# A change to a kernel

A Trainium2 kernel in raw Bass. Each change is traced through the code before it is run; then its result is given, and at the end why.

## The inputs

From the reference program:

~~~python
kernel_name = 'mk_gnn_resnorm_d1_gnn_r8_07de26'
~~~

The reference program's inputs, by name, type and shape:

~~~text
x: float32 [12500, 64]
src: int32 [400000]
dst: int32 [400000]
L0_gnn_w_lin: float32 [64, 64]
L0_gnn_b_lin: float32 [64]
L0_gnn_enc_in_w: float32 [64, 192]
L0_gnn_enc_in_b: float32 [192]
L0_gnn_enc_out_w: float32 [64, 64]
L0_gnn_enc_out_b: float32 [64]
L0_gnn_enc_ff_w: float32 [64, 64]
L0_gnn_enc_ff_b: float32 [64]
L0_gnn_pma_lin_w: float32 [64, 64]
L0_gnn_pma_lin_b: float32 [64]
L0_gnn_pma_seed: float32 [1, 64]
L0_gnn_pma_in_w: float32 [64, 192]
L0_gnn_pma_in_b: float32 [192]
L0_gnn_pma_out_w: float32 [64, 64]
L0_gnn_pma_out_b: float32 [64]
L0_gnn_pma_ff_w: float32 [64, 64]
L0_gnn_pma_ff_b: float32 [64]
L0_gnn_dec_in_w: float32 [64, 192]
L0_gnn_dec_in_b: float32 [192]
L0_gnn_dec_out_w: float32 [64, 64]
L0_gnn_dec_out_b: float32 [64]
L0_gnn_dec_ff_w: float32 [64, 64]
L0_gnn_dec_ff_b: float32 [64]
~~~

## The kernel

This version passes the check below. Parts that the changes do not touch are left out, as marked.

~~~python
from contextlib import ExitStack
import concourse.bass as bass
from concourse import mybir
ALU = mybir.AluOpType
ACT = mybir.ActivationFunctionType
F32 = mybir.dt.float32
I32 = mybir.dt.int32
BF16 = mybir.dt.bfloat16
AX_X = mybir.AxisListType.X
P = 128
D = 64
DEG = 32
QUADS = P // DEG
OCT = 8
PAIRS = OCT // 2
OCTS_PER_IT = P // (QUADS * OCT)
RING = 8
# ... lines 18 to 20 left out
SAMPLES = 1250
SAMPLE_TILES = 10
ROW = 3 * D
# ... lines 24 to 29 stand in the diff
L_NORM = 3
L_ATTEND = 4
# ... lines 32 to 44 left out
AT_SEARCH = -6
AT_STRETCH = -8
AT_SHIFT = -4
AT_ROWS = -15
class Step:
    def __init__(self, group, at, octets):
        self.group, self.at, self.looped, self.octets = group, at, not isinstance(group, int), octets
# ... lines 52 to 54 left out
    def batch(self, lag):
        return self.group * (PERIOD // 2) + (self.at - lag) // 2
    def iteration(self, lag):
# ... lines 58 to 63 stand in the diff
        return self.looped or 0 <= self.at - lag < self.octets
    def has_batch(self, lag):
        return (self.at - lag) % 2 == 0 and (self.looped or 0 <= self.at - lag < self.octets)
    def has_iteration(self, lag):
        return (self.at - lag) % 4 == 0 and (self.looped or 0 <= self.at - lag < self.octets)
def wait(eng, sem, count):
    if isinstance(count, int) and count <= 0:
        return
    eng.wait_ge(sem, count)
def wait_apart(eng, sem, count, passed):
    if isinstance(count, int) and count <= 0:
        return
    eng.wait_ge(sem, count)
    if not isinstance(count, int):
        eng.sem_inc(passed, 1)
def gnn_kernel(nc, a, out):
    x, src, dst = a["x"], a["src"], a["dst"]
    w = {k[len("L0_gnn_"):]: v for k, v in a.items() if k.startswith("L0_gnn_")}
    N, E = x.shape[0], src.shape[0]
    ITS = -(-N // P)
    NPAD = ITS * P
# ... lines 85 to 90 stand in the diff
    assert x.shape[1] == D and SAMPLES * STRIDE == E and STRIDE % DEG == 0 and WIN < 512 and ITS % 2 == 0
    SAMPLE_ROWS = SAMPLES // SAMPLE_TILES
    assert (SAMPLES - 1) // 16 * 16 == SAMPLES - 2 and ITS - (CHUNKS - 1) * CHUNK == 2 and CHUNKS > STAGED
# ... lines 94 to 99 stand in the diff
        return min(max(-(-N // QUADS) - octet * OCT, 0), OCT)
    LOOP_FROM = L_Y + 1
    GROUPS = (OCTETS - LOOP_FROM) // PERIOD - 1
    LOOP_TO = LOOP_FROM + PERIOD * GROUPS
    END = OCTETS + L_Y
    EARLY = (LOOP_TO - 1 - L_Y) // OCTS_PER_IT + 1
    NORM_PARTS = 7
    PARTS = [(EARLY * i // NORM_PARTS, EARLY * (i + 1) // NORM_PARTS) for i in range(NORM_PARTS)] + [(EARLY, ITS)]
    assert LOOP_TO + 1 + 2 * NORM_PARTS < END
    with ExitStack() as ctx:
        def sb(name, shape, dt=F32):
            return ctx.enter_context(nc.sbuf_tensor(name, shape, dt))
        def sem(name):
            return ctx.enter_context(nc.semaphore(name))
        win_table = nc.dram_tensor("win_table", (SAMPLES, 2 * WIN), I32).ap()
        table = nc.dram_tensor("node_table", (N, ROW), F32).ap()
        gathered = sb("gathered", [P, RING, OCT * ROW])
        probs_diag = sb("probs_diag", [P, 2, 2 * OCT, P])
        qT = sb("qT", [P, 4, 512])
        hT = sb("hT", [P, RING, 512])
        h_apart = sb("h_apart", [P, 2, PAIRS, QUADS, 2, DEG])
        h2 = sb("h2", [P, 2, 512])
        xb = sb("xb", [P, 2, 512])
# ... lines 123 to 129 stand in the diff
        share = sb("share", [P, 16])
        idx = sb("idx", [P, 4, DEG], I32)
        count_turned = sb("count_turned", [P, DEG])
        count_slot = sb("count_slot", [P, ITS * DEG])
        rows = sb("rows", [P, ITS, D])
# ... lines 135 to 141 left out
        pool_part = sb("pool_part", [P, 512])
# ... lines 143 to 152 left out
        ident = sb("ident", [P, P])
# ... lines 154 to 157 left out
        iota_j = sb("iota_j", [P, DEG])
# ... lines 159 to 162 left out
        wtab = sb("wtab", [P, ROW])
# ... lines 164 to 181 left out
        samples = sb("samples", [P, SAMPLES])
        sample_i = sb("sample_i", [SAMPLE_ROWS, SAMPLE_TILES], I32)
# ... lines 184 to 196 stand in the diff
        below_bits = sb("below_bits", [P, BITS], I32)
        bit_of = sb("bit_of", [P, BITS], I32)
        count = sb("count", [P, 2, 1])
# ... lines 200 to 205 stand in the diff
        ps_slots = ps_scores.rearrange("p o (t j) -> p o t j", j=DEG)
        ps_iota = ps[:, B_S, 256:256 + DEG]
# ... lines 208 to 211 left out
        ps_samples = psf[:, 5 * 512:5 * 512 + SAMPLES]
# ... lines 213 to 215 left out
        w_tab = sem("w_tab")
        w_tab_pe = sem("w_tab_pe")
        samples_in = sem("samples_in")
        samples_ps = sem("samples_ps")
        samples_sb = sem("samples_sb")
        table_in = sem("table_in")
        out_done = sem("out_done")
        pool_cst = sem("pool_cst")
        pool_zero = sem("pool_zero")
        dve_zero = sem("dve_zero")
        parts_zero = sem("parts_zero")
        dve_chain = sem("dve_chain")
        prep = sem("prep")
# ... lines 229 to 233 left out
        x_turned = sem("x_turned")
        x_copied = sem("x_copied")
# ... lines 236 to 245 stand in the diff
        shifted = sem("shifted")
        count_ok = sem("count_ok")
        counts_read = sem("counts_read")
        g_in = [sem(f"g_in{i}") for i in range(RING)]
        idx_ready = sem("idx_ready")
# ... lines 251 to 299 left out
        ln_inv = sem("ln_inv")
        ln_shifted = sem("ln_shifted")
# ... lines 302 to 307 stand in the diff
            with eng.Fori(0, GROUPS) as group:
                for k in range(PERIOD):
                    body(Step(group, LOOP_FROM + k, OCTETS))
# ... lines 311 to 313 left out
        def vec(name, lo=0, hi=D):
# ... lines 315 to 347 left out
        POOL_CONSTS = 4
        X_PARTS = [(0, 12), (12, 32), (32, 52), (52, 76), (76, FULL)]
        def part_of(m):
            return sum(1 for lo, _ in X_PARTS if lo <= m) - 1 if m < FULL else len(X_PARTS)
        def by_partition(t):
            return t[0:FULL * P].rearrange("(p m) d -> p m d", m=FULL)
        @block.sync
        def _(sp):
            sp.dma_start(sample_i[:, :], dst.rearrange("(p k n) -> p k n", k=SAMPLE_TILES, n=STRIDE)[:, :, 0],
                         allow_slow_non_contiguous=True).then_inc(samples_in, 16)
            sp.wait_ge(dve_zero, 1)
            sp.dma_start(rows[0:LAST, FULL, :], x[N - LAST:N, :]).then_inc(x_in[len(X_PARTS)], 16)
            for i, (lo, hi) in enumerate(X_PARTS):
# ... lines 361 to 380 stand in the diff
                             bass.AP(tensor=edges.tensor, offset=0, ap=[[STRIDE, whole], [1, WIN]])
                             ).then_inc(table_in, 16)
                sp.dma_start(win_table[whole:SAMPLES, c * WIN:(c + 1) * WIN],
# ... lines 384 to 386 left out
            for part, (lo, end) in enumerate(PARTS):
                sp.wait_ge(normed, part + 1)
                hi = min(end, ITS - 1)
                sp.dma_start(by_partition(out)[:, lo:hi, :], rows[:, lo:hi, :]).then_inc(out_done, 16)
                stores += 1
                if end == ITS:
                    sp.dma_start(out[N - LAST:N, :], rows[0:LAST, ITS - 1, :]).then_inc(out_done, 16)
# ... lines 394 to 396 left out
        def _(pool):
            nc.gpsimd.iota(node_i[:, 0:FULL], [[1, FULL]], 0, QUADS * FULL).then_inc(pool_cst, 1)
            nc.gpsimd.iota(node_i[:, FULL:ITS], [[1, 1]], FULL * P, QUADS).then_inc(pool_cst, 1)
            nc.gpsimd.iota(iota_ji[:, :], [[1, DEG]], 0, 0).then_inc(pool_cst, 1)
            nc.gpsimd.memset(ident[:, :], 0.0).then_inc(pool_zero, 1)
            pool.wait_ge(pool_zero, 1)
            def one_where_zero(view, pattern, base, mult=1):
                nc.gpsimd.affine_select(out=view, in_=view, compare_op=ALU.not_equal, fill=1.0, base=base,
                                        pattern=pattern, channel_multiplier=mult).then_inc(pool_cst, 1)
            one_where_zero(ident[:, :], [[-1, P]], 0)
            def gather_windows(u, buffer, at):
                wait_apart(pool, win_idx_ready, u - (DIRECT - 1), pool_passed)
                pool.indirect_dma_start(
                    out=windows[:, buffer, 0:2 * WIN], out_offset=None, in_=win_table,
                    in_offset=bass.IndirectOffsetOnAxis(ap=win_idx[:, at:at + 1], axis=0)).then_inc(win_in[buffer], 16)
            def gather_direct(u):
# ... lines 413 to 433 stand in the diff
                        pool.wait_ge(table_in, 64)
                    at = s.slot(AT_STRETCH, PERIOD) // OCTS_PER_IT
                    gather_windows(s.iteration(AT_STRETCH), at % 2, at)
# ... lines 437 to 442 stand in the diff
                        out=gathered[:, s.slot(0, RING), t * ROW:(t + 1) * ROW], out_offset=None, in_=table,
                        in_offset=bass.IndirectOffsetOnAxis(
                            ap=idx[:, first // DEG, first % DEG + t:first % DEG + t + 1], axis=0),
                    ).then_inc(g_in[s.slot(0, RING)], 16)
# ... lines 447 to 500 stand in the diff
            pe.transpose(ps[0:D, 3, 3 * D:4 * D], d_in[:, 2 * D:3 * D], ident[0:D, 0:D]).then_inc(prep_pe, 1)
            pe.matmul(ps[0:D, 4, 0:1], p_in[:, 0:D], c_("seed"), start=True, stop=True).then_inc(prep_pe, 1)
            pe.matmul(ps[0:D, 4, 1:2], wraw[:, 0:D], c_("b_lin"), start=True, stop=True).then_inc(prep_pe, 1)
            pe.matmul(ps[0:D, 4, 2:3], wraw[:, 2 * D:3 * D], c_("b_lin"), start=True, stop=True).then_inc(prep_pe, 1)
            pe.wait_ge(prep, 1)
            pe.matmul(ps[:, 6, D:D + 1], both(wkT2_), c_("bq1"), start=True, stop=True).then_inc(prep_pe, 1)
            pe.matmul(ps[:, 6, 3 * D:3 * D + 1], both(wo2), c_("bv1"), start=True, stop=True).then_inc(prep_pe, 1)
            pe.matmul(ps[:, 6, 3 * D + 1:3 * D + 2], both(wkT2), c_("qs"), start=True, stop=True).then_inc(prep_pe, 1)
            pe.matmul(ps[:, 6, 3 * D + 2:3 * D + 3], both(wide), c_("bk2"), start=True, stop=True).then_inc(prep_pe, 1)
# ... lines 510 to 512 left out
                      ).then_inc(prep_pe, 1)
            pe.matmul(ps[0:D, 7, 0:D], wv23[:, 0, :], mats["p_out"][:, :], start=True, stop=True).then_inc(prep_pe, 1)
# ... lines 515 to 520 stand in the diff
                    mm = pe.transpose(ps[:, bank, p * P:(p + 1) * P],
                                      gathered[:, s.slot(0, RING), lo:lo + 2 * ROW - 2:3], ident[:, :])
                return mm
            def step(s):
                if s.has(L_ATTEND):
# ... lines 526 to 528 left out
                    for p in range(PAIRS):
                        for h in range(2):
                            lo = (2 * p + h) * ROW + 2
                            mm = pe.matmul(ps[D * h:D * h + D, B_AV, p * P:(p + 1) * P],
# ... lines 533 to 546 left out
                if s.has(L_BACK):
# ... lines 548 to 552 left out
                    for p in range(PAIRS):
                        mm = pe.transpose(ps[:, B_HX, p * P:(p + 1) * P],
                                          xp[:, s.slot(L_BACK, 2), p * P:(p + 1) * P], ident[:, :])
                    mm.then_inc(back_ps, 1)
                    c = s.slot(L_BACK, OCTS_PER_IT)
                    if c == 0:
                        wait(pe, s2_sb, s.iteration(L_BACK))
                    for p in range(PAIRS):
                        mm = pe.matmul(ps_seed[DEG * c:DEG * c + DEG, :], seed_u[:, 6 - 2 * p:38 - 2 * p],
                                       xp[:, s.slot(L_BACK, 2), p * P:(p + 1) * P],
                                       start=(p == 0), stop=(p == PAIRS - 1))
                    mm.then_inc(seed_ps, 1)
# ... lines 565 to 572 stand in the diff
                    wait(pe, h2_sb, s.octet(L_FF - 1))
                    pe.matmul(ps[:, B_FF, :], ff_diag[:, :], h2[:, s.slot(L_FF, 2), :], start=True, stop=True
# ... lines 575 to 581 left out
                if s.has_iteration(L_POOL):
                    wait(pe, weights2_ok, s.iteration(L_POOL) + 1)
                    wait(pe, y_ok, s.iteration(L_POOL))
                    wait(pe, back_sb, s.octet(L_POOL - OCTS_PER_IT))
                    for c in range(OCTS_PER_IT):
                        mm = pe.matmul(ps[DEG * c:DEG * c + DEG, B_POOL, :],
# ... lines 588 to 594 left out
                if s.has_iteration(L_OUT):
                    if s.has_iteration(L_WEIGHTS):
                        wait(pe, weights2_ok, s.iteration(L_WEIGHTS) + 1)
# ... lines 598 to 602 left out
                if s.has_batch(L_SCORES):
                    wait(pe, p_norm, s.batch(L_SCORES))
                    wait(pe, q_sb, s.octet(L_SCORES - 2))
                    wait_apart(pe, h_parted, s.octet(L_SCORES - 2) * 2, pe_passed)
                    if s.has_iteration(L_SCORES):
                        m = s.iteration(L_SCORES)
                        wait_apart(pe, count_ok, m + 1, pe_passed)
                        par = s.slot(L_SCORES, RING) // OCTS_PER_IT
                        pe.matmul(ps_counts[:, 0:QUADS], fold, count_quad[:, par, :], start=True, stop=True)
                        pe.matmul(ps_counts[:, QUADS:QUADS + 1], pool_perm, count[:, par, :], start=True, stop=True)
                    for o in range(2):
                        for p in range(PAIRS):
                            for q in range(QUADS):
                                lo = p * P + DEG * q
                                mm = pe.matmul(
# ... lines 618 to 621 left out
                    mm.then_inc(s_ps, 1)
            def fin_op(s, lag, ready, out_, lhs, rhs):
                wait_apart(pe, ready, s.iteration(lag) + 1, pe_passed)
                if rhs is ident:
                    mm = pe.transpose(out_, lhs[:, :], rhs[0:lhs.shape[0], 0:lhs.shape[0]])
                else:
                    mm = pe.matmul(out_, lhs[:, :], rhs[:, :], start=True, stop=True)
                mm.then_inc(fin_ps, 1)
            steps(pe, step)
        @block.scalar
        def _(act):
            def copy(o, i):
# ... lines 634 to 654 stand in the diff
                    nc.scalar.activation(hid1[:, :], ps_fin[0:D, :], ACT.Identity, bias=c_("b1")).then_inc(hid1_ok, 1)
                if s.has_iteration(L_OUT):
                    wait(act, fin_ps, s.iteration(L_OUT) * 6 + 4)
                    nc.scalar.activation(hid2[:, :], ps_fin[0:D, :], ACT.Identity, bias=c_("b3")).then_inc(hid2_ok, 1)
                if s.has_iteration(L_SEED_T):
                    wait(act, s2_diff, s.iteration(L_SEED_T) + 1)
                    nc.scalar.activation(scores2[:, :], scores2[:, :], ACT.Exp).then_inc(p2_exp, 1)
                if s.has_iteration(L_DEC1):
                    wait(act, fin_ps, s.iteration(L_DEC1) * 6 + 1)
                    copy(pooledT[:, :], ps_fin[0:D, :]).then_inc(pooledT_ok, 1)
# ... lines 665 to 668 left out
                if s.has(0):
# ... lines 670 to 679 left out
                    wait(act, h2_sb, s.octet(RING - 1))
                    copy(hT[:, s.slot(0, RING), :], ps[:, B_HX, :]).then_inc(h_sb, 1)
# ... lines 682 to 686 left out
                if s.has_batch(L_SOFTMAX):
                    wait(act, s_diff, s.batch(L_SOFTMAX) + 1)
# ... lines 689 to 695 stand in the diff
                                     ).then_inc(ln_std, 1)
            steps(act, step)
            deviation(EARLY, ITS, 2)
        @block.vector
        def _(dve):
            V = nc.vector
            chained = [0]
            def link(ins):
                chained[0] += 1
                ins.then_inc(dve_chain, 1)
                dve.wait_ge(dve_chain, chained[0])
# ... lines 707 to 720 stand in the diff
                                       float(-(QUADS * DEG - 1) * FULL * q), None, ALU.add)
            link(last)
            for q in range(QUADS):
                last = V.tensor_scalar(node_f[DEG * q:DEG * q + DEG, FULL:ITS], node_i[DEG * q:DEG * q + DEG, FULL:ITS],
# ... lines 725 to 733 left out
            def weights_done(ins, n):
                ins.then_inc(w_tab, 1)
                dve.wait_ge(w_tab, n)
            dve.wait_ge(w_first, 16 * len(FIRST_LOADS))
            V.tensor_copy(wtab[:, 1:ROW:3], wlin[:, :])
            dve.wait_ge(w_tab_pe, 2)
            V.tensor_copy(wlinT, ps[0:D, 3, 0:D])
            V.tensor_copy(wkT2_[:, 1, :], ps[0:D, 3, D:2 * D])
            weights_done(V.tensor_copy(wkT2_[:, 0, :], ps[0:D, 3, D:2 * D]), 1)
            dve.wait_ge(w_tab_pe, 4)
            for i in range(2):
# ... lines 745 to 765 stand in the diff
                dve.wait_ge(sampled, count)
            def rows_of(u, at):
                count_rows(u, at, u + 1)
                V.tensor_scalar(win_idx[:, at:at + 1], win_row[:, at:at + 1], -1.0, None, ALU.add).then_inc(win_idx_ready, 1)
            def elements_of(u):
                count_rows(u, u % 2, u + 1)
                V.tensor_scalar(win_first[:, u:u + 1], win_row[:, u % 2:u % 2 + 1], -1.0, float(STRIDE), ALU.add, ALU.mult
                                ).then_inc(win_first_ok, 1)
# ... lines 774 to 787 stand in the diff
                V.tensor_scalar(flags[1][:, :], dst_win, node, None, ALU.is_lt, ALU.add, accum_out=below[:, :]
                                ).then_inc(found, 1)
                V.tensor_scalar(flags[2][:, :], dst_win, node, None, ALU.is_le, ALU.add, accum_out=upto[:, :]
                                ).then_inc(found, 1)
                dve.wait_ge(found, u * 2 + 2)
                V.tensor_copy(below_i[:, :], below[:, :]).then_inc(found_int, 1)
                V.tensor_scalar(count[:, h, :], upto[:, :], below[:, :], float(DEG), ALU.subtract, ALU.min
                                ).then_inc(found_int, 1)
                dve.wait_ge(found_int, u * 2 + 2)
                V.tensor_tensor(below_bits[:, :], below_i[:, :].broadcast_to((P, BITS)), bit_of[:, :], ALU.bitwise_and
                                ).then_inc(bits_ok, 1)
                V.tensor_scalar(count_quad[:, h, :], quad_of[:, :], count[:, h, :], None, ALU.mult).then_inc(count_ok, 1)
                V.transpose(count_turned[:, :], count[:, h, :].broadcast_to((P, DEG))).then_inc(bits_ok, 1)
                wait_apart(dve, bits_ok, u * 2 + 2, dve_passed)
                V.tensor_copy(count_slot[:, bass.ds(u * DEG, DEG)], count_turned[:, :])
            def shift(u, buffer, bits):
                src_win = windows[:, buffer, WIN:2 * WIN + DEG]
                for b in bits:
                    far = min((1 << b) - 1, WIN - (1 << b)) + DEG
                    V.copy_predicated(src_win[:, 0:far], below_bits[:, b:b + 1].broadcast_to((P, far)),
                                      src_win[:, 1 << b:(1 << b) + far]).then_inc(shifted, 1)
                    wait_apart(dve, shifted, u * BITS + (BITS - b), dve_passed)
            def index_of(buffer, at):
# ... lines 811 to 844 stand in the diff
                V.tensor_copy(t, mats["enc_out"][:, :])
            for i in range(2):
# ... lines 847 to 862 left out
            link(V.tensor_tensor(c_("b1"), c_("b1"), c_("seed"), ALU.add))
            for t, n in ((ff_diag, P), (mats["p_ff"], D), (mats["d_ff"], D)):
# ... lines 865 to 873 stand in the diff
                if s.has_batch(L_SOFTMAX):
                    n = s.batch(L_SOFTMAX)
                    dve.wait_ge(s_ps, n + 1)
                    V.tensor_tensor(
                        empty[:, :].rearrange("p (o t j) -> p o t j", o=2, j=DEG),
                        ps_iota.unsqueeze(1).unsqueeze(1).broadcast_to((P, 2, OCT, DEG)),
                        count_slot[:, bass.ds(n * 16, 16)].rearrange("p (o t) -> p o t", o=2).unsqueeze(3).broadcast_to(
                            (P, 2, OCT, DEG)), ALU.is_ge).then_inc(mask_ok, 1)
# ... lines 882 to 938 left out
                part = -1 if s.looped else s.at - (LOOP_TO + 1)
                if part == 0:
                    moments(0, EARLY, 0)
                part = part // 2 - 1 if part % 2 == 0 and part // 2 <= NORM_PARTS else -1
# ... lines 943 to 990 left out
                if s.has_iteration(L_POOL):
                    m = s.iteration(L_POOL)
                    dve.wait_ge(pool_ps, m + 1)
                    V.tensor_tensor(pool_part[:, :].rearrange("p (t d) -> p t d", d=D),
                                    ps[:, B_POOL, :].rearrange("p (t d) -> p t d", d=D),
                                    tile_of[:, :].unsqueeze(2).broadcast_to((P, OCT, D)), ALU.mult
                                    ).then_inc(pool_own, 1)
                    dve.wait_ge(pool_own, m + 1)
                    wait(dve, fin_ps, m * 6 - 5 if s.looped or m > 0 else 0)
                    V.tensor_reduce(pooled[:, :], pool_part[:, :].rearrange("p (t d) -> p d t", d=D), AX_X, ALU.add
                                    ).then_inc(pooled_ok, 1)
# ... lines 1002 to 1017 stand in the diff
                for q in range(first, last):
                    lo = DEG * q
                    V.transpose(probs_diag[lo:lo + DEG, s.slot(L_NORM, 4) // 2, :, lo:lo + DEG],
                                pr[lo:lo + DEG, :].rearrange("p (t j) -> p t j", j=DEG)).then_inc(p_diag, 1)
            def out_rows(s):
                m = s.iteration(L_OUT)
                if s.has_iteration(L_WEIGHTS):
                    dve.wait_ge(seedT_ps, s.iteration(L_WEIGHTS) + 1)
# ... lines 1026 to 1044 left out
            def moments(lo, hi, before):
                dve.wait_ge(stats_ok, hi)
                mean, half, var = (lnv[:, i, lo:hi] for i in range(3))
# ... lines 1048 to 1057 left out
            def by_row(part, i):
                lo, hi = PARTS[part]
                return lnv[:, i, lo:hi].unsqueeze(2).broadcast_to((P, hi - lo, D))
            def norm_shift(part):
                lo, hi = PARTS[part]
                if lo in (0, EARLY):
                    first, last = (0, EARLY) if lo == 0 else (EARLY, ITS)
# ... lines 1065 to 1068 left out
            def norm_scale(part):
                lo, hi = PARTS[part]
# ... lines 1071 to 1092 left out
~~~

## The check

Each version is built for the chip and then run in the instruction-level simulator with its race detector on. The run must end, and the outputs must be finite and agree with the reference within bounds. A version can fail by a data race, a semaphore race, a deadlock, NaN or inf, wrong values, a read of memory that it has not written, or a refusal by the build. The simulator fills memory that was never written with NaN and refuses most reads of bytes that still belong to an earlier tile.

## Change 1, to the kernel above

~~~diff
--- before.py
+++ after.py
@@ -24,6 +24,8 @@
 CHUNK = 4
 STAGED = 16
 DIRECT = 4
+FILLED = 3
+DIRECT_BUFFER = (0, 1, 2, 0)
 PERIOD = 16
 L_SCORES = 1
 L_SOFTMAX = 2
@@ -58,6 +60,8 @@
         return self.group * (PERIOD // 4) + (self.at - lag) // 4
     def round(self, lag):
         return self.group * (PERIOD // RING) + (self.at - lag) // RING
+    def period(self, lag):
+        return self.group + (self.at - lag) // PERIOD
     def slot(self, lag, n):
         return (self.at - lag) % n
     def has(self, lag):
@@ -85,6 +89,7 @@
     LAST = N - (ITS - 1) * P
     FULL = ITS - 1
     CHUNKS = -(-ITS // CHUNK)
+    FILLS = 2 * FILLED
     OCTETS = -(-N // (QUADS * OCT))
     STRIDE = E // SAMPLES
     WIN = STRIDE + DEG
@@ -94,6 +99,20 @@
     assert STAGED * CHUNK * ROW == RING * OCT * ROW
     BITS = 9
     SHIFTS = 6
+    FILL_AFTER = (13, 16, 19, 22)
+    ITEMS = [item for c in range(CHUNKS)
+             for item in [("chunk", c)] + [("fill", f) for f, at in enumerate(FILL_AFTER) if at == c]]
+    AHEAD = len(ITEMS)
+    ITEMS += [("fill", f) for f in range(len(FILL_AFTER), FILLS)]
+    def pairs_in(i):
+        kind, n = ITEMS[i]
+        return (min((n + 1) * CHUNK, ITS) - n * CHUNK) // 2 if kind == "chunk" else CHUNK // 2
+    def place_of(i):
+        kind, n = ITEMS[i]
+        return n if kind == "fill" or n < STAGED else STAGED // 2 + (n - STAGED) % (STAGED // 2)
+    def kept_from(i):
+        kind, n = ITEMS[i]
+        return n if kind == "fill" else n - STAGED // 2 if n >= STAGED else None
     def tiles_of(octet):
         if not isinstance(octet, int):
             return OCT
@@ -123,7 +142,7 @@
         xp = sb("xp", [P, 2, 512])
         xp_rows = sb("xp_rows", [P, RING, 512])
         empty = sb("empty", [P, 512])
-        consts = sb("consts", [P, 512])
+        consts = sb("consts", [P, 2 * P])
         probs = sb("probs", [P, 2, 512])
         top = sb("top", [P, 16])
         total = sb("total", [P, 16])
@@ -184,13 +203,13 @@
         sample_f = sb("sample_f", [SAMPLE_ROWS, SAMPLE_TILES])
         sample_diag = xp_rows[0:SAMPLE_ROWS, :, :].rearrange("p s n -> p (s n)")[
             :, 24 * D:24 * D + SAMPLES].rearrange("p (k r) -> p k r", k=SAMPLE_TILES)
-        ones = sb("ones", [SAMPLE_ROWS, P])
-        flags = [sb(f"flags{i}", [P, n]) for i, n in enumerate((SAMPLES, WIN, WIN))]
+        ones = pool_part[0:SAMPLE_ROWS, 0:P]
+        flags = [sb(f"flags{i}", [P, n], BF16) for i, n in enumerate((SAMPLES, WIN, WIN))]
         win_row = sb("win_row", [P, 4])
         win_idx = sb("win_idx", [P, 4], I32)
         win_first = sb("win_first", [P, DIRECT])
         win_elem = sb("win_elem", [P, DIRECT], I32)
-        windows = sb("windows", [P, 2, 2 * WIN + DEG], I32)
+        windows = sb("windows", [P, 3, 2 * WIN + DEG], I32)
         below = sb("below", [P, 1])
         below_i = sb("below_i", [P, 1], I32)
         upto = sb("upto", [P, 1])
@@ -200,6 +219,7 @@
         count_quad = sb("count_quad", [P, 2, QUADS])
         staged = gathered[:, :, :].rearrange("p s n -> p (s n)").rearrange("p (c n) -> p c n", c=STAGED)
         turned = qT[:, 0:2, 0:2 * P]
+        x_slots = hT[:, RING // 2:RING, :].rearrange("p s n -> p (s n)")
         ps = ctx.enter_context(nc.psum_tensor("ps", [P, 8, 512], F32))
         B_Q, B_HX, B_S, B_AV, B_FF, B_POOL, B_SEED = 0, 1, 2, 4, 5, 6, 7
         ps_scores = ps[:, B_S:B_S + 2, :].rearrange("p o n -> p (o n)").rearrange("p (o n) -> p o n", o=2)[:, :, 0:256]
@@ -236,10 +256,11 @@
         tab_ps = sem("tab_ps")
         tab_even = sem("tab_even")
         tab_odd = sem("tab_odd")
-        tab_out = [sem(f"tab_out{i}") for i in range(-(-CHUNKS // 8))]
+        tab_out = [sem(f"tab_out{i}") for i in range(-(-CHUNKS // 4))]
+        x_got = [sem(f"x_got{i}") for i in range(FILLS)]
         samples_read = sem("samples_read")
         x_in = [sem(f"x_in{i}") for i in range(6)]
-        win_in = [sem(f"win_in{i}") for i in range(2)]
+        win_in = [sem(f"win_in{i}") for i in range(3)]
         found = sem("found")
         found_int = sem("found_int")
         bits_ok = sem("bits_ok")
@@ -302,6 +323,9 @@
         normed = sem("normed")
         pe_passed, pool_passed, dve_passed = sem("pe_passed"), sem("pool_passed"), sem("dve_passed")
         block = ctx.enter_context(nc.Block())
+        def gathers_of(s, lag, tiles):
+            first = 1 if s.slot(lag, RING) < FILLED else 0
+            return s.round(lag) * (16 * OCT) + (16 * tiles - 16 * OCT * first)
         def steps(eng, body):
             for t in range(LOOP_FROM):
                 body(Step(0, t, OCTETS))
@@ -361,20 +385,20 @@
                 sp.dma_start(rows[:, lo:hi, :], by_partition(x)[:, lo:hi, :]).then_inc(x_in[i], 16)
             sp.wait_ge(dve_zero, 2)
             later = WEIGHT_LOADS + DIAG_LOADS
-            for c in range(CHUNKS):
-                for d_, s_ in later[c::CHUNKS]:
+            for i, (kind, c) in enumerate(ITEMS):
+                if kind == "fill":
+                    continue
+                for d_, s_ in later[c:12 * len(later):12] if c < 12 else []:
                     sp.dma_start(d_, s_).then_inc(w_in, 16)
-                sp.wait_ge(tab_even, c + 1)
-                sp.wait_ge(tab_odd, c + 1)
+                sp.wait_ge(tab_even, i + 1)
+                sp.wait_ge(tab_odd, i + 1)
+                chunk = staged[:, place_of(i), :]
                 if c < CHUNKS - 1:
                     sp.dma_start(by_partition(table)[:, c * CHUNK:(c + 1) * CHUNK, :],
-                                 staged[:, c % STAGED, :].rearrange("p (m n) -> p m n", m=CHUNK)
-                                 ).then_inc(tab_out[c // 8], 16)
+                                 chunk.rearrange("p (m n) -> p m n", m=CHUNK)).then_inc(tab_out[c // 4], 16)
                 else:
-                    sp.dma_start(by_partition(table)[:, FULL - 1, :], staged[:, c % STAGED, 0:ROW]
-                                 ).then_inc(tab_out[c // 8], 16)
-                    sp.dma_start(table[N - LAST:N, :], staged[0:LAST, c % STAGED, ROW:2 * ROW]
-                                 ).then_inc(tab_out[c // 8], 16)
+                    sp.dma_start(by_partition(table)[:, FULL - 1, :], chunk[:, 0:ROW]).then_inc(tab_out[c // 4], 16)
+                    sp.dma_start(table[N - LAST:N, :], chunk[0:LAST, ROW:2 * ROW]).then_inc(tab_out[c // 4], 16)
             whole = (SAMPLES - 1) // 16 * 16
             for c, edges in enumerate((dst, src)):
                 sp.dma_start(win_table[0:whole, c * WIN:(c + 1) * WIN],
@@ -413,21 +437,27 @@
                 pool.wait_ge(win_elem_ready, u + 1)
                 for c, edges in enumerate((dst, src)):
                     pool.indirect_dma_start(
-                        out=windows[:, u % 2, c * WIN:(c + 1) * WIN], out_offset=None,
+                        out=windows[:, DIRECT_BUFFER[u], c * WIN:(c + 1) * WIN], out_offset=None,
                         in_=edges.rearrange("(n o) -> n o", o=1),
-                        in_offset=bass.IndirectOffsetOnAxis(ap=win_elem[:, u:u + 1], axis=0)).then_inc(win_in[u % 2], 16)
-            for u in range(2):
+                        in_offset=bass.IndirectOffsetOnAxis(ap=win_elem[:, u:u + 1], axis=0)).then_inc(win_in[DIRECT_BUFFER[u]], 16)
+            nc.gpsimd.memset(probs_diag[:, :, :, :], 0.0).then_inc(parts_zero, 1)
+            nc.gpsimd.memset(h_apart[:, :, :, :, :, :], 0.0).then_inc(parts_zero, 1)
+            for u in range(3):
                 gather_direct(u)
+            pool.wait_ge(idx_ready, 1)
+            for t in range(FILLED * OCT):
+                pool.indirect_dma_start(
+                    out=x_slots[:, t * D:(t + 1) * D], out_offset=None, in_=x,
+                    in_offset=bass.IndirectOffsetOnAxis(ap=idx[:, 0, t:t + 1], axis=0)).then_inc(x_got[t // CHUNK], 16)
             for i in range(len(tab_out)):
-                stored = 2 if i == len(tab_out) - 1 else 8
+                stored = 2 if i == len(tab_out) - 1 else 4
                 pool.wait_ge(tab_out[i], 16 * stored)
             def step(s):
                 if not s.has(0):
                     return
-                if not s.looped and s.at in (0, 12 + AT_STRETCH):
-                    u = 2 + (s.at > 0)
-                    pool.wait_ge(idx_ready, u - 1)
-                    gather_direct(u)
+                if not s.looped and s.at == 12 + AT_STRETCH:
+                    pool.wait_ge(idx_ready, 2)
+                    gather_direct(3)
                 if s.has_iteration(AT_STRETCH) and (s.looped or s.at >= 16 + AT_STRETCH):
                     wait_apart(pool, idx_ready, s.iteration(AT_STRETCH) - 1, pool_passed)
                     if not s.looped and s.at == 16 + AT_STRETCH:
@@ -437,6 +467,8 @@
                 wait_apart(pool, av_ps, s.octet(RING - 1), pool_passed)
                 if s.has_iteration(0):
                     wait_apart(pool, idx_ready, s.iteration(0) + 1, pool_passed)
+                if not s.looped and s.at < FILLED:
+                    return
                 first = s.slot(0, PERIOD) * OCT
                 for t in range(tiles_of(s.octet(0))):
                     pool.indirect_dma_start(
@@ -447,54 +479,64 @@
             steps(pool, step)
         @block.tensor
         def _(pe):
+            flat = sample_diag[:, :, :].rearrange("p k r -> p (k r)")
+            def spread(lo, hi):
+                pe.matmul(ps_samples[:, lo:hi], ones, flat[:, lo:hi], start=True, stop=True).then_inc(samples_ps, 1)
+            def both(t):
+                return t.rearrange("p a b -> p (a b)")
+            pe.wait_ge(samples_sb, 1)
+            spread(0, 512)
             pe.wait_ge(w_first, 16 * len(FIRST_LOADS))
             pe.wait_ge(pool_cst, POOL_CONSTS)
             pe.transpose(ps[0:D, 3, 0:D], wlin[0:D, :], ident[0:D, 0:D]).then_inc(w_tab_pe, 1)
             pe.transpose(ps[0:D, 3, D:2 * D], wraw[:, D:2 * D], ident[0:D, 0:D]).then_inc(w_tab_pe, 1)
+            spread(512, 1024)
             pe.wait_ge(w_tab, 1)
             pe.matmul(ps[0:D, 4, 0:D], wraw[:, 0:D], wlinT, start=True, stop=True).then_inc(w_tab_pe, 1)
             pe.matmul(ps[0:D, 4, D:2 * D], wraw[:, 2 * D:3 * D], wlinT, start=True, stop=True).then_inc(w_tab_pe, 1)
+            spread(1024, SAMPLES)
             pe.wait_ge(w_tab, 2)
-            def both(t):
-                return t.rearrange("p a b -> p (a b)")
             pe.matmul(ps[:, 3, 2 * D:3 * D], both(wqT2), wkT2_[:, 0, :], start=True, stop=True).then_inc(w_tab_pe, 1)
             pe.matmul(ps[:, 3, 3 * D:4 * D], both(wvT2), mats["enc_out"][:, :], start=True, stop=True
                       ).then_inc(w_tab_pe, 1)
-            pe.wait_ge(samples_sb, 1)
-            flat = sample_diag[:, :, :].rearrange("p k r -> p (k r)")
-            for lo in range(0, SAMPLES, 512):
-                hi = min(lo + 512, SAMPLES)
-                pe.matmul(ps_samples[:, lo:hi], ones[:, :], flat[:, lo:hi], start=True, stop=True
-                          ).then_inc(samples_ps, 1)
-            def turn_x(c):
-                last = min((c + 1) * CHUNK, ITS)
-                for i in sorted({part_of(m) for m in range(c * CHUNK, last)}):
-                    pe.wait_ge(x_in[i], 16)
-                wait(pe, x_copied, c - 1)
-                for k in range((last - c * CHUNK) // 2):
-                    m = c * CHUNK + 2 * k
-                    mm = pe.transpose(ps[:, c % 2, k * P:(k + 1) * P],
-                                      rows[:, m:m + 2, :].rearrange("p m d -> p (m d)"), ident[:, :])
+            def turn_x(i):
+                kind, n = ITEMS[i]
+                wait(pe, x_copied, i - 1)
+                if kind == "fill":
+                    pe.wait_ge(x_got[n], 16 * CHUNK)
+                    for k in range(CHUNK // 2):
+                        lo = (CHUNK * n + 2 * k) * D
+                        mm = pe.transpose(ps[:, i % 2, k * P:(k + 1) * P], x_slots[:, lo:lo + 2 * D], ident[:, :])
+                else:
+                    last = min((n + 1) * CHUNK, ITS)
+                    for part in sorted({part_of(m) for m in range(n * CHUNK, last)}):
+                        pe.wait_ge(x_in[part], 16)
+                    for k in range((last - n * CHUNK) // 2):
+                        m = n * CHUNK + 2 * k
+                        mm = pe.transpose(ps[:, i % 2, k * P:(k + 1) * P],
+                                          rows[:, m:m + 2, :].rearrange("p m d -> p (m d)"), ident[:, :])
                 mm.then_inc(x_turned, 1)
-            turn_x(0)
-            for c in range(CHUNKS):
-                if c + 1 < CHUNKS:
-                    turn_x(c + 1)
-                if c == 0:
-                    pe.wait_ge(w_tab, 3)
-                pe.wait_ge(x_copied, c + 1)
-                wait(pe, tab_even, c - 1)
-                wait(pe, tab_odd, c - 1)
-                if c == 1:
-                    pe.wait_ge(samples_read, 1)
-                for k in range((min((c + 1) * CHUNK, ITS) - c * CHUNK) // 2):
-                    for h in range(2):
-                        mm = pe.matmul(ps[:, 4 + c % 2 - 2 * h, k * ROW:(k + 1) * ROW],
-                                       turned[D * h:D * h + D, c % 2, k * P:(k + 1) * P],
-                                       wtab[D * h:D * h + D, :], start=True, stop=True)
-                mm.then_inc(tab_ps, 1)
-            pe.wait_ge(tab_even, CHUNKS)
-            pe.wait_ge(tab_odd, CHUNKS)
+            def rows_made(lo, hi):
+                turn_x(lo)
+                for i in range(lo, hi):
+                    if i + 1 < hi:
+                        turn_x(i + 1)
+                    if i == 0:
+                        pe.wait_ge(w_tab, 3)
+                    pe.wait_ge(x_copied, i + 1)
+                    wait(pe, tab_even, i - 1)
+                    wait(pe, tab_odd, i - 1)
+                    if i == 1:
+                        pe.wait_ge(samples_read, 1)
+                    for k in range(pairs_in(i)):
+                        for h in range(2):
+                            mm = pe.matmul(ps[:, 4 + i % 2 - 2 * h, k * ROW:(k + 1) * ROW],
+                                           turned[D * h:D * h + D, i % 2, k * P:(k + 1) * P],
+                                           wtab[D * h:D * h + D, :], start=True, stop=True)
+                    mm.then_inc(tab_ps, 1)
+            rows_made(0, AHEAD)
+            pe.wait_ge(tab_even, AHEAD)
+            pe.wait_ge(tab_odd, AHEAD)
             pe.wait_ge(w_in, ALL_WEIGHTS)
             pe.transpose(ps[0:D, 3, D:2 * D], p_in[:, D:2 * D], ident[0:D, 0:D]).then_inc(prep_pe, 1)
             pe.transpose(ps[0:D, 3, 2 * D:3 * D], p_in[:, 2 * D:3 * D], ident[0:D, 0:D]).then_inc(prep_pe, 1)
@@ -515,6 +557,7 @@
             pe.matmul(ps[0:D, 7, D:2 * D], wv23[:, 1, :], mats["d_out"][:, :], start=True, stop=True
                       ).then_inc(prep_pe, 1)
             pe.wait_ge(prep, 2)
+            rows_made(AHEAD, len(ITEMS))
             def turn(s, c, bank):
                 for p in range(PAIRS):
                     lo = 2 * p * ROW + c
@@ -565,8 +608,12 @@
                 if s.has(0):
                     wait(pe, q_sb, s.octet(0))
                     landed = tiles_of(s.octet(0))
-                    if landed:
-                        pe.wait_ge(g_in[s.slot(0, RING)], s.round(0) * (16 * OCT) + 16 * landed)
+                    if not s.looped and s.at < FILLED:
+                        filled = ITEMS.index(("fill", 2 * s.at + 1)) + 1
+                        pe.wait_ge(tab_even, filled)
+                        pe.wait_ge(tab_odd, filled)
+                    elif landed:
+                        pe.wait_ge(g_in[s.slot(0, RING)], gathers_of(s, 0, landed))
                     turn(s, 0, B_Q).then_inc(q_ps, 1)
                 if s.has(L_FF):
                     wait(pe, xp_sb, s.octet(L_FF))
@@ -634,21 +681,24 @@
                 return nc.scalar.activation(o, i, ACT.Copy)
             for d_, s_ in FIRST_LOADS:
                 act.dma_start(d_, s_).then_inc(w_first, 16)
-            def turned_x(c):
-                width = P * (min((c + 1) * CHUNK, ITS) - c * CHUNK) // 2
-                act.wait_ge(x_turned, c + 1)
-                wait(act, tab_ps, c - 1)
-                copy(turned[:, c % 2, 0:width], ps[:, c % 2, 0:width]).then_inc(x_copied, 1)
-            turned_x(0)
-            for c in range(CHUNKS):
-                if c + 1 < CHUNKS:
-                    turned_x(c + 1)
-                pairs = (min((c + 1) * CHUNK, ITS) - c * CHUNK) // 2
-                act.wait_ge(tab_ps, c + 1)
-                if c >= STAGED:
-                    act.wait_ge(tab_out[(c - STAGED) // 8], 16 * 8)
-                copy(staged[:, c % STAGED, :].rearrange("p (k h n) -> p k h n", k=2, h=2)[:, 0:pairs, 0, :],
-                     ps[:, 4 + c % 2, 0:pairs * ROW].rearrange("p (k n) -> p k n", k=pairs)).then_inc(tab_even, 1)
+            def turned_x(i):
+                width = P * pairs_in(i)
+                act.wait_ge(x_turned, i + 1)
+                wait(act, tab_ps, i - 1)
+                copy(turned[:, i % 2, 0:width], ps[:, i % 2, 0:width]).then_inc(x_copied, 1)
+            def rows_even(lo, hi):
+                turned_x(lo)
+                for i in range(lo, hi):
+                    if i + 1 < hi:
+                        turned_x(i + 1)
+                    act.wait_ge(tab_ps, i + 1)
+                    if kept_from(i) is not None:
+                        act.wait_ge(tab_out[kept_from(i) // 4], 16 * 4)
+                    copy(staged[:, place_of(i), :].rearrange("p (k h n) -> p k h n", k=2, h=2)[:, 0:pairs_in(i), 0, :],
+                         ps[:, 4 + i % 2, 0:pairs_in(i) * ROW].rearrange("p (k n) -> p k n", k=pairs_in(i))
+                         ).then_inc(tab_even, 1)
+            rows_even(0, AHEAD)
+            rows_even(AHEAD, len(ITEMS))
             def step(s):
                 if s.has_iteration(L_DEC2):
                     wait(act, fin_ps, s.iteration(L_DEC2) * 6 + 2)
@@ -689,7 +739,7 @@
                     nc.scalar.activation(ps_scores, ps_scores, ACT.Exp).then_inc(p_exp, 1)
                 if not s.looped and s.at == LOOP_TO + 2:
                     deviation(0, EARLY, 1)
-            act.wait_ge(parts_zero, 1)
+            act.wait_ge(parts_zero, 2)
             def deviation(lo, hi, n):
                 act.wait_ge(ln_ok, 5 * n)
                 nc.scalar.activation(lnv[:, 3, lo:hi], lnv[:, 2, lo:hi], ACT.Sqrt, bias=eps[:, 0:1], scale=1.0
@@ -707,14 +757,21 @@
             V.memset(rows[:, FULL, :], 0.0).then_inc(dve_zero, 1)
             V.memset(ff_diag[:, :], 0.0)
             V.memset(pma_diag[:, :], 0.0).then_inc(dve_zero, 1)
-            V.memset(ones[:, :], 1.0)
+            V.memset(ones, 1.0)
+            dve.wait_ge(pool_cst, POOL_CONSTS)
+            dve.wait_ge(samples_in, 16)
+            link(V.tensor_copy(sample_f[:, :], sample_i[:, :]))
+            V.tensor_tensor(sample_diag[:, :, :],
+                            ident[0:SAMPLE_ROWS, 0:SAMPLE_ROWS].unsqueeze(1).broadcast_to(
+                                (SAMPLE_ROWS, SAMPLE_TILES, SAMPLE_ROWS)),
+                            sample_f[:, :].unsqueeze(2).broadcast_to((SAMPLE_ROWS, SAMPLE_TILES, SAMPLE_ROWS)),
+                            ALU.mult).then_inc(samples_sb, 1)
             V.memset(consts[:, :], 0.0)
             V.memset(windows[:, :, 2 * WIN:2 * WIN + DEG], 0)
             for b in range(BITS):
                 V.memset(bit_of[:, b:b + 1], 1 << b)
             V.memset(seed_u[:, :], 0.0)
             V.memset(eps[:, :], EPS)
-            dve.wait_ge(pool_cst, POOL_CONSTS)
             V.tensor_copy(iota_j[:, :], iota_ji[:, :])
             for q in range(QUADS):
                 last = V.tensor_scalar(node_f[DEG * q:DEG * q + DEG, :], node_i[DEG * q:DEG * q + DEG, :],
@@ -745,21 +802,14 @@
                 V.tensor_copy(wqT2[:, i, :], ps[0:D, 4, 0:D])
                 last = V.tensor_copy(wvT2[:, i, :], ps[0:D, 4, D:2 * D])
             weights_done(last, 2)
-            dve.wait_ge(w_tab_pe, 6)
-            V.tensor_scalar(wtab[:, 0:ROW:3], ps[:, 3, 2 * D:3 * D], D ** -0.5, None, ALU.mult)
-            weights_done(V.tensor_copy(wtab[:, 2:ROW:3], ps[:, 3, 3 * D:4 * D]), 3)
-            dve.wait_ge(samples_in, 16)
-            link(V.tensor_copy(sample_f[:, :], sample_i[:, :]))
-            V.tensor_tensor(sample_diag[:, :, :],
-                            ident[0:SAMPLE_ROWS, 0:SAMPLE_ROWS].unsqueeze(1).broadcast_to(
-                                (SAMPLE_ROWS, SAMPLE_TILES, SAMPLE_ROWS)),
-                            sample_f[:, :].unsqueeze(2).broadcast_to((SAMPLE_ROWS, SAMPLE_TILES, SAMPLE_ROWS)),
-                            ALU.mult).then_inc(samples_sb, 1)
             dve.wait_ge(samples_ps, 3)
             last = V.tensor_copy(samples[:, :], ps_samples)
             last.then_inc(samples_read, 1)
             dve.wait_ge(samples_read, 1)
             link(V.memset(samples[:, 0:1], -1.0))
+            dve.wait_ge(w_tab_pe, 6)
+            V.tensor_scalar(wtab[:, 0:ROW:3], ps[:, 3, 2 * D:3 * D], D ** -0.5, None, ALU.mult)
+            weights_done(V.tensor_copy(wtab[:, 2:ROW:3], ps[:, 3, 3 * D:4 * D]), 3)
             def count_rows(u, h, count):
                 V.tensor_scalar(flags[0][:, :], samples[:, :], node_f[:, bass.ds(u, 1)], None, ALU.is_lt, ALU.add,
                                 accum_out=win_row[:, h:h + 1]).then_inc(sampled, 1)
@@ -774,14 +824,17 @@
                 dve.wait_ge(win_first_ok, u + 1)
                 V.tensor_scalar(win_elem[:, u:u + 1], win_first[:, u:u + 1], float(E - WIN), None, ALU.min
                                 ).then_inc(win_elem_ready, 1)
-            def landed(u, half):
-                direct = 2 if not isinstance(half, int) else min(half + 1, 2)
-                dve.wait_ge(win_in[u], half * 16 + (16 + 16 * direct))
-            def search(u, h, buffer, at):
-                count_edges(u, h, buffer)
-                shift(u, buffer, range(BITS - 1, SHIFTS - 1, -1))
-                shift(u, buffer, range(SHIFTS - 1, -1, -1))
-                index_of(buffer, at)
+            def direct_landed(u):
+                b = DIRECT_BUFFER[u]
+                dve.wait_ge(win_in[b], 32 * DIRECT_BUFFER[0:u + 1].count(b))
+            def landed(s):
+                u = s.iteration(AT_SEARCH)
+                if not s.looped and u < DIRECT:
+                    direct_landed(u)
+                    return DIRECT_BUFFER[u]
+                b = s.slot(AT_SEARCH, RING) // OCTS_PER_IT
+                dve.wait_ge(win_in[b], s.round(AT_SEARCH) * 16 + (32 * DIRECT_BUFFER.count(b) - 16))
+                return b
             def count_edges(u, h, buffer):
                 dst_win = windows[:, buffer, 0:WIN]
                 node = node_f[:, bass.ds(u, 1)]
@@ -811,34 +864,33 @@
                 src_win = windows[:, buffer, WIN:2 * WIN + DEG]
                 V.transpose(idx[:, at, :], src_win[:, 0:DEG]).then_inc(idx_ready, 1)
             elements_of(0)
-            def table_odd(c):
-                pairs = (min((c + 1) * CHUNK, ITS) - c * CHUNK) // 2
-                dve.wait_ge(tab_ps, c + 1)
-                if c >= STAGED:
-                    dve.wait_ge(tab_out[(c - STAGED) // 8], 16 * 8)
-                V.tensor_copy(staged[:, c % STAGED, :].rearrange("p (k h n) -> p k h n", k=2, h=2)[:, 0:pairs, 1, :],
-                              ps[:, 2 + c % 2, 0:pairs * ROW].rearrange("p (k n) -> p k n", k=pairs)
+            def table_odd(i):
+                dve.wait_ge(tab_ps, i + 1)
+                if kept_from(i) is not None:
+                    dve.wait_ge(tab_out[kept_from(i) // 4], 16 * 4)
+                V.tensor_copy(staged[:, place_of(i), :].rearrange("p (k h n) -> p k h n", k=2, h=2)[:, 0:pairs_in(i), 1, :],
+                              ps[:, 2 + i % 2, 0:pairs_in(i) * ROW].rearrange("p (k n) -> p k n", k=pairs_in(i))
                               ).then_inc(tab_odd, 1)
-            for c in range(CHUNKS):
-                table_odd(c)
-                if c in (2, 4, 6):
-                    elements_of(c // 2)
-                if c == 8:
-                    landed(0, 0)
-                    search(0, 0, 0, 0)
-                if c == 12:
-                    landed(1, 0)
-                    search(1, 1, 1, 1)
-                if c == 16:
-                    V.memset(probs_diag[:, :, :, :], 0.0)
-                if c == 18:
-                    V.memset(h_apart[:, :, :, :, :, :], 0.0).then_inc(parts_zero, 1)
+            for i in range(AHEAD):
+                table_odd(i)
+                if i in (1, 3, 10):
+                    elements_of((1, 3, 10).index(i) + 1)
+                if i in (6, 12):
+                    u = i // 6 - 1
+                    direct_landed(u)
+                    count_edges(u, u, u)
+                if i in (7, 13):
+                    u = i // 6 - 1
+                    shift(u, u, range(BITS - 1, SHIFTS - 1, -1))
+                if i in (8, 14):
+                    u = i // 6 - 1
+                    shift(u, u, range(SHIFTS - 1, -1, -1))
+                    index_of(u, u)
             marked = [0]
             def mark(ins):
                 marked[0] += 1
                 ins.then_inc(prep, 1)
                 dve.wait_ge(prep, marked[0])
-            V.tensor_copy(ps_iota, iota_j[:, :])
             dve.wait_ge(w_in, ALL_WEIGHTS)
             dve.wait_ge(prep_pe, 6)
             for t in (wo2[:, 0, :], wo2[:, 1, :]):
@@ -865,9 +917,15 @@
                 V.tensor_tensor(t[:, :], t[:, :], ident[0:n, 0:n], ALU.add)
             V.tensor_copy(mats["wvo2"][:, :], ps[0:D, 7, 0:D])
             mark(V.tensor_tensor(mats["wvo3"][:, :], ps[0:D, 7, D:2 * D], ident[0:D, 0:D], ALU.add))
+            for i in range(AHEAD, len(ITEMS)):
+                table_odd(i)
+            dve.wait_ge(tab_odd, len(ITEMS))
+            V.tensor_copy(ps_iota, iota_j[:, :])
+            dve.wait_ge(parts_zero, 2)
             def by_slot(ap):
                 return ap.rearrange("p (t j) -> p t j", j=DEG)
             iota_slots = iota_j[:, :].unsqueeze(1).broadcast_to((P, 2, DEG))
+            searched = [0]
             def step(s):
                 if s.has_iteration(L_Y):
                     y_rows(s)
@@ -1002,16 +1060,15 @@
                 if s.has_iteration(AT_SEARCH) and (s.looped or s.at >= 8 + AT_SEARCH):
                     u = s.iteration(AT_SEARCH)
                     par = s.slot(AT_SEARCH, RING) // OCTS_PER_IT
-                    landed(par, s.round(AT_SEARCH))
-                    count_edges(u, par, par)
-                    shift(u, par, range(BITS - 1, SHIFTS - 1, -1))
+                    searched[0] = landed(s)
+                    count_edges(u, par, searched[0])
+                    shift(u, searched[0], range(BITS - 1, SHIFTS - 1, -1))
                 if s.has_iteration(AT_SHIFT) and (s.looped or s.at >= 8 + AT_SHIFT):
-                    par = s.slot(AT_SHIFT, RING) // OCTS_PER_IT
-                    shift(s.iteration(AT_SHIFT), par, range(SHIFTS - 1, -1, -1))
+                    shift(s.iteration(AT_SHIFT), searched[0], range(SHIFTS - 1, -1, -1))
                     for lag in (12, 11, 10, 9):
                         if s.has(lag):
-                            dve.wait_ge(g_in[s.slot(lag, RING)], s.round(lag) * (16 * OCT) + 16 * OCT)
-                    index_of(par, s.slot(AT_SHIFT, PERIOD) // OCTS_PER_IT)
+                            wait(dve, g_in[s.slot(lag, RING)], gathers_of(s, lag, OCT))
+                    index_of(searched[0], s.slot(AT_SHIFT, PERIOD) // OCTS_PER_IT)
                 if s.has_iteration(AT_ROWS) and (s.looped or s.at >= 4 * DIRECT + AT_ROWS):
                     rows_of(s.iteration(AT_ROWS), s.slot(AT_ROWS, PERIOD) // OCTS_PER_IT)
             def to_diagonal(s, pr, first, last):
~~~

### Trace

**1. Hunks in order.**
- Constants: `FILLED = 3`, `DIRECT_BUFFER = (0, 1, 2, 0)`; `period`, `FILLS`, `ITEMS`, `place_of`, `kept_from`.
- SBUF: `consts` is halved, `ones` becomes a view of `pool_part`, `flags` become BF16, `windows` gets 3 buffers, `x_slots` is a view of `hT` slots 4..7.
- Semaphores: `tab_out` per 4 chunks, `x_got`, a third `win_in`; `gathers_of` lowers `g_in` counts.
- SP: stores follow `ITEMS`; later loads are spread over 12 chunks.
- Pool: takes the two big memsets, three direct gathers and x-row gathers into `x_slots`; direct gather 3 stays in step 4; octets 0..2 are not gathered.
- PE: sample spread is earlier, `rows_made` runs in two parts, step 0..2 waits change.
- ACT: `rows_even`, `parts_zero` 2.
- DVE: sample work is earlier, `table_odd` by item, searches are split, `ps_iota` is later, `landed`/`searched` choose the window buffer.

**2. Shapes.** Are the constants consistent? The passing code waits for 2 stores in its last `tab_out`, so CHUNKS % 8 == 1. With CHUNKS = 25, ITS = 98. `tab_out` then has 7 entries, the last holding chunk 24 alone with two DMAs: 32, matching `stored = 2`. Any CHUNKS of the form 8k+1 gives the same remainder by 4.

**3. Staging places.** Chunk 16 goes to place 8, kept from chunk 8, and waits on `tab_out[2]` for 64, filled by chunks 8..11. Chunk 24 goes to place 8, kept from chunk 16, `tab_out[4]`, chunks 16..19. Fill 0 (after chunk 13) takes place 0 and waits for `tab_out[0]`. Fill 5 takes place 5 and waits for `tab_out[1]`. Octet 2 is places 4 and 5 (1536 floats), and PE at step 2 waits for the item of fill 5 on both semaphores. These agree.

**4. Space and operands.** `consts` drops 1024 bytes per partition, `ones` 512, `flags` 1954 × 2 = 3908 if WIN is 352; a third window adds 736 × 4 = 2944. The total shrinks. The BF16 flags hold only 0 or 1, and their sums go to `win_row`, `below`, `upto` in fp32. Column use of `consts` is in lines left out.

**5. Sample path and PSUM.** `spread` writes banks 5, 6, 7 in aligned parts of 512, 512 and 226. It reads `ones` and `sample_diag` after `samples_sb` 1. DVE gives `w_tab` 2 before it waits for `samples_ps` 3, and PE issues the third spread before waiting for `w_tab` 2, so there is no cycle. Item 1 writes bank 5 after `samples_read` 1; bank 3 is free after `w_tab` 3. `ones` is dead once DVE passes `samples_ps` 3, long before `pool_part` is written by the pooling step.

**6. Fills.** Pool gathers 24 tiles of 64 floats into `x_slots`: 1536 of 2048 floats. Each `x_got` receives 4 × 16 = 64, and PE waits for `16 * CHUNK` = 64. ACT passes `x_turned` for the last item before its steps, so `hT` slot 4 is written after the reads. Index column `idx[:, 0, t]` for t below 24 comes from `index_of(0, 0)`, and Pool waits for `idx_ready` 1. The two parts of `rows_made` use banks 0 to 5; PE waits for `prep` 2 before the second part, and `ps_iota` is written after `tab_odd` of all items.

**7. Moved memsets.** Pool increments `parts_zero` twice, and ACT and DVE both wait for 2 before their steps. This also replaces DVE's own later waits (`link`, `mark`), which covered its memset of `probs_diag` before. Pool does not wait for anything DVE gives after those steps begin, so no cycle arises.

**8. Gather counts.** Slot 0 in round 0 is filled, not gathered; `gathers_of` for round 1 and 8 tiles gives 128 + 128 − 128 = 128, the first real octet in that slot. Slot 3 keeps 128 in round 0. A count of 0 for slots 0..2 in round 0 is skipped by `wait`.

**9. Window buffers, first three.** Direct gathers 0, 1, 2 go to buffers 0, 1, 2, each giving its own `win_in` 32. At step 4 Pool waits for `idx_ready` 2 and issues gather 3 into buffer 0. `idx_ready` 2 means `index_of(0)` and `index_of(1)` are done, so the old content of buffer 0 is finished with.

**10. Who next writes buffer 0?** At Pool step 8, `s.at >= 16 + AT_STRETCH` holds. `iteration(-8)` is (8+8)//4 = 4; `slot(-8, 16)` is 0, so `at % 2` is buffer 0. The wait is `wait_apart(pool, idx_ready, s.iteration(AT_STRETCH) - 1, ...)`, which is 3. That count means iteration 2 is finished. In the old layout iteration 2 was the last user of buffer 0; now iteration 2 lives in buffer 2 and the last user of buffer 0 is iteration 3, which needs `idx_ready` 4.

**11. Does something else order it?** DVE searches iteration 3 at step 6 (`iteration(-6)` = 3, `searched[0]` = 0), and ends with `shift` and `index_of(0, ...)` at step 8. The other Pool waits in its steps before the step 8 gather are: `table_in` 64, `win_idx_ready` 4 − 3 = 1, given by `rows_of(4)` at DVE step 1; `av_ps` up to step 7 with count 0 or below, skipped; `idx_ready` 1 at step 0; `idx_ready` 2 and `win_elem_ready` 4 at step 4. The wait for `av_ps` 1 at step 8 stands after the gather. None covers DVE's reads and `copy_predicated` writes of buffer 0 for iteration 3. The gather of window 4 writes `windows[:, 0, 0:2 * WIN]` unordered with them. It is also unordered with direct gather 3, since the Trainium skill ("DMA: Bandwidth & Descriptors") says DMAs through the same engine or queue are not ordered without a completion wait.

**12. Side effect on the semaphore.** `direct_landed(3)` waits for `win_in[0]` ≥ 64: 32 from gather 0 and 32 from the two DMAs of gather 3. The 16 of window 4 is not ordered behind that wait and could stand in for part of it. This is the same missing edge seen as a semaphore race.

**13. Later trips.** Iteration 4 waits for 2·16 + 48 = 80 on `win_in[0]`, which equals 64 + 16. Iteration 5 waits for 32 + 16 = 48 on buffer 1. From iteration 5 the two-apart wait covers buffers again: its buffer 1 was last used by iteration 1. Only iteration 4 is uncovered.

**14. Weighing.** One edge is missing on every schedule: Pool's gather of window 4 into buffer 0 against iteration 3 in that buffer. The memory conflict should be reported first; the unordered increment of `win_in[0]` is the nearest alternative. Wrong values could follow only if a run were allowed to continue. The forecast is a data race.

Verdict before the run: it fails with a data race (chance of passing: 7 in 100).

### Result

The version failed with a data race.

~~~text
PsumBankConflict: PSUM bank conflict (core 0): PE WRITE(ps) and the earlier DVE READ(ps) both use PSUM bank 3, partitions 0-31, and nothing orders them: the earlier instruction is DVE instruction #146 and engine PE is only synchronized with DVE instructions through #145.
Prior Instruction I-7112 : DVE TensorCopy wait:S[tab_out1]>=64 out=[dt.float32@gathered_set+3264:[[12288, 128], [384, 2], [1, 192]]] in=[dt.float32@ps_set+1536:[[4096, 128], [1, 384]]]  update:S[tab_odd]++1
Current Instruction I-2138 :  PE Matmult wait:S[count_ok]>=1 out=[dt.float32@ps_set+1792:[[4096, 128], [1, 4]]] in=[dt.float32@count_quad_set:[[8, 128], [1, 4]], dt.float32@consts_set:[[256, 128], [1, 128]]] start_tensor_calc=True stop_tensor_calc=True tile_size=(128, 128) tile_position=(0, 0) 
~~~

## Trying a fix

The DVE read of bank 3 writes `gathered_set+3264`, which is place 4, odd half (4 * 768 + 192), and waits for `tab_out1`: it is `table_odd(29)`, fill 4. The PE Matmult is the first write of `ps_counts`, at step 1. With `AHEAD` = 29, `rows_made(AHEAD, len(ITEMS))` waits at most for `tab_odd` 29, and step 1 only for fill 3. Count 31 is not reached until step 2. Splitting the items therefore lost the bank's handover. Moving `ps_iota` behind them lost another: its bank 2 write gives PE nothing before the scores. One increment on that copy, awaited before the first counts, supplies both and leaves steps 0 and 1 their early turns. Separately, step 10's buffer 0 clash stands; buffer 1 for window 3 cures it without a later wait.

~~~diff
--- before.py
+++ after.py
@@ -26,5 +26,5 @@
 DIRECT = 4
 FILLED = 3
-DIRECT_BUFFER = (0, 1, 2, 0)
+DIRECT_BUFFER = (0, 1, 2, 1)
 PERIOD = 16
 L_SCORES = 1
@@ -654,4 +654,6 @@
                     if s.has_iteration(L_SCORES):
                         m = s.iteration(L_SCORES)
+                        if not s.looped and s.at == L_SCORES:
+                            pe.wait_ge(tab_odd, len(ITEMS) + 1)
                         wait_apart(pe, count_ok, m + 1, pe_passed)
                         par = s.slot(L_SCORES, RING) // OCTS_PER_IT
@@ -921,5 +923,5 @@
                 table_odd(i)
             dve.wait_ge(tab_odd, len(ITEMS))
-            V.tensor_copy(ps_iota, iota_j[:, :])
+            V.tensor_copy(ps_iota, iota_j[:, :]).then_inc(tab_odd, 1)
             dve.wait_ge(parts_zero, 2)
             def by_slot(ap):
~~~

DVE waits for `tab_odd` 31 before the `ps_iota` copy, so count 32 covers both bank 3 and bank 2, and DVE needs nothing from PE's steps to reach it. Window 3 enters buffer 1 after `idx_ready` 2; window 4 finds buffer 0 free at 3, window 5 finds buffer 1 free at 4. Their landing counts become 48 and 80, as `landed` computes. The remaining risk is a further hidden fault in left-out lines touched by the large change. Chance of passing: 77 in 100.

The patched version passed the check.

The run confirms that the patched version passes, with the bank handover and the window buffers changed together; it was not run on a chip. The `tab_odd` edges cure the reported fault. No run tested `DIRECT_BUFFER` alone, so its effect rests on the code. Given up: step 1's counts and scores now wait for the last fill and the `ps_iota` copy, which makes step 2's `tab_odd` wait redundant. The numbers 29 and 32 assume CHUNKS = 25.

## Why change 1 failed

The deciding rule is the PSUM page's in the Trainium skill: two engines must be kept apart by bank × quadrant, not by address. Before the change `pe.wait_ge(tab_odd, CHUNKS)` preceded every step, and `pe.wait_ge(prep, 2)` covered the `ps_iota` copy.

For the window buffer the rule is that a refill must wait for the last user of that buffer. Two buffers in turn made the wait two iterations back enough. If the two PSUM accesses overlap on a chip, the page gives an error and wrong data; whether they do is not run.

The trace in hindsight. The verdict before the run was right, but by another cause. Steps 9 to 12 decided it with `windows[:, 0]`: Pool waits for `idx_ready` 3 where iteration 3 needs 4. Recounted, that edge is missing in the failing version too, though the run stopped elsewhere. The patched version moves window 3 to buffer 1; no run shows that clash by itself.

Step 14 is false: "One edge is missing on every schedule" (fill 4's read of bank 3, fill 5's read of bank 2 and the `ps_iota` write of bank 2 also lack theirs), and so is its guess that the window conflict "should be reported first".

Step 7's reason is false as worded: Pool does wait in its steps for `idx_ready` 3, which DVE gives in its own steps. No cycle arises from the memsets because Pool issues both before those waits.

Step 6 never asked which PE wait covers the second part's copies. Step 2's CHUNKS = 25 follows from the 12500 rows of `x`: ITS = 98, and 98 over `CHUNK` 4 rounds up to 25.

To carry over. When a loop over PSUM banks is split and a second part moved behind a full wait, count the consumer increments of the last items and find the wait that covers them before another engine next accesses the same bank and quadrant, even at other columns.
